# A change to a kernel

A Trainium2 kernel in raw Bass. Each change is traced through the code before it is run; then its result is given, and at the end why.

## The inputs

From the reference program:

~~~python
kernel_name = 'mk_dlrm_tower_d1_rec_r8_184d38'
~~~

The reference program's inputs, by name, type and shape:

~~~text
dense_ctx: float32 [1024, 16]
ids: int32 [1024, 39]
tbl_0: float32 [1000, 16]
tbl_1: float32 [1000, 16]
tbl_2: float32 [1250, 16]
tbl_3: float32 [125000, 16]
tbl_4: float32 [1000, 16]
tbl_5: float32 [125000, 16]
tbl_6: float32 [12500, 16]
tbl_7: float32 [1250, 16]
tbl_8: float32 [125000, 16]
tbl_9: float32 [1000, 16]
tbl_10: float32 [1250, 16]
tbl_11: float32 [12500, 16]
tbl_12: float32 [12500, 16]
tbl_13: float32 [125000, 16]
tbl_14: float32 [12500, 16]
tbl_15: float32 [12500, 16]
tbl_16: float32 [1250, 16]
tbl_17: float32 [1250, 16]
tbl_18: float32 [1000, 16]
tbl_19: float32 [1250, 16]
tbl_20: float32 [12500, 16]
tbl_21: float32 [12500, 16]
tbl_22: float32 [1250, 16]
tbl_23: float32 [12500, 16]
tbl_24: float32 [1250, 16]
tbl_25: float32 [1000, 16]
tbl_26: float32 [1000, 16]
tbl_27: float32 [125000, 16]
tbl_28: float32 [125000, 16]
tbl_29: float32 [125000, 16]
tbl_30: float32 [1000, 16]
tbl_31: float32 [12500, 16]
tbl_32: float32 [125000, 16]
tbl_33: float32 [12500, 16]
tbl_34: float32 [1250, 16]
tbl_35: float32 [125000, 16]
tbl_36: float32 [12500, 16]
tbl_37: float32 [125000, 16]
tbl_38: float32 [1250, 16]
W_top1: float32 [272, 512]
b_top1: float32 [512]
W_top2: float32 [512, 256]
b_top2: float32 [256]
W_top3: float32 [256, 1]
L0_rec_W0: float32 [1521, 128]
L0_rec_W1: float32 [2496, 128]
L0_rec_W2: float32 [2496, 128]
L0_rec_b0: float32 [128]
L0_rec_b1: float32 [128]
L0_rec_b2: float32 [128]
~~~

## The kernel

This version passes the check below. Parts that the changes do not touch are left out, as marked.

~~~python
from contextlib import ExitStack
import numpy as np
import concourse.bass as bass
from concourse import mybir
F32 = mybir.dt.float32
F32R = mybir.dt.float32r
I32 = mybir.dt.int32
U32 = mybir.dt.uint32
ALU = mybir.AluOpType
ACT = mybir.ActivationFunctionType
AX = mybir.AxisListType
P = 128
FIELDS = 39
FP = 40
D = 16
BATCH = 1024
GROUPS = BATCH // P
K = 4
CHUNKS = GROUPS * K
B = P // K
N = D * B
E = P // B
GATHERS = FP // E
HALF = GATHERS // 2 * D
S = 128
H = 64
QI, QN = 5, 8
RJ, RN = 4, 16
PAIR_TILES = QI * RJ
ROT, ROWS0 = 3, 3 * FP
FAR = 23
TILES0 = (4, 3)
AGAIN = 25
# ... lines 34 to 44 stand in the diff
    def __init__(self, g, k, first=None):
        self.g, self.k = g, k
        self.c = K * g + k
        self.edge = self.c if isinstance(self.c, int) else None
        self.like = Chunk(first, k) if first is not None else self
def count_before(sizes, layer, chunk):
    a, b, c = sizes
    step = chunk.c + layer - 2
    if chunk.edge is None or 0 <= chunk.edge + layer - 2 <= CHUNKS - 3:
        return 2 * a + b + (a + b + c) * step + (0, a, a + b)[layer]
    if step < 0:
        return (step + 2) * a + (0, a, 0)[layer]
    full = 2 * a + b + (a + b + c) * (CHUNKS - 2)
    return full + (step - (CHUNKS - 2)) * (b + c) + (0, 0, b if step == CHUNKS - 2 else 0)[layer]
def plain_no(layer, chunk, op):
# ... lines 60 to 65 stand in the diff
    ctx = ExitStack()
    with ctx:
        def sb(name, shape, dt=F32):
            return ctx.enter_context(nc.sbuf_tensor(name, shape, dt))
        def ps(name, shape):
            return ctx.enter_context(nc.psum_tensor(name, shape, F32))
        def sem(name):
            return ctx.enter_context(nc.semaphore(name))
        x_rows = nc.dram_tensor("x_rows", (GROUPS, K, FP + AGAIN, N), F32).ap()
        h_rows = [nc.dram_tensor(f"h{n}_rows", (GROUPS, K, H, N), F32).ap() for n in (1, 2)]
# ... lines 76 to 84 stand in the diff
        bt2 = sb("bt2", [P, T2])
        dense_y = sb("dense_y", [33, BATCH])
# ... lines 87 to 93 stand in the diff
        xt = sb("xt", [HALF, 2, 2, E, B])
        lx = sb("lx", [ROWS0, 2, N])
        ly = sb("ly", [ROWS0, 4, N])
        xa = sb("xa", [P, 2, QI, N])
        hb = [sb(f"hb{n}", [P, RJ, N]) for n in (1, 2)]
        zp = sb("zp", [P, PLAIN_RING, 4, N])
        zs = sb("zs", [P, SPLIT_RING, 4, N])
        zh = sb("zh", [P, SPLIT_RING, 4, N], F32R)
        zl = sb("zl", [P, SPLIT_RING, 4, N], F32R)
        hst = sb("hst", [P, N])
        r01 = sb("r01", [P, K, N])
        r2 = sb("r2", [P, K, N])
        sum01 = sb("sum01", [P, K, B])
        sum2 = sb("sum2", [P, K, B])
# ... lines 108 to 116 stand in the diff
        mlp_loaded = sem("mlp_loaded")
        w0_folded = sem("w0_folded")
        w_high = sem("w_high")
        w_low = sem("w_low")
        ident_zeroed = sem("ident_zeroed")
        ident_made = sem("ident_made")
        ids_loaded = sem("ids_loaded")
        starts_loaded = sem("starts_loaded")
        index_ready = sem("index_ready")
        gathered = [sem(f"gathered{k}") for k in range(K)]
        x_transposed = sem("x_transposed")
        xt_copied = sem("xt_copied")
        x_stored = [sem(f"x_stored{i}") for i in range(2)]
        l0_loaded = [sem(f"l0_loaded{i}") for i in range(2)]
        xa_loaded = [sem(f"xa_loaded{i}") for i in range(2)]
        hb_loaded = [sem(f"hb{n}_loaded") for n in (1, 2)]
        plain_ready = sem("plain_ready")
# ... lines 134 to 140 stand in the diff
        h_stored = [sem(f"h{n}_stored") for n in (1, 2)]
        r01_summed = sem("r01_summed")
        r2_summed = sem("r2_summed")
        mlp1_done = sem("mlp1_done")
        h1_ready = sem("h1_ready")
        mlp2_done = sem("mlp2_done")
        h2_ready = sem("h2_ready")
        mlp3_done = sem("mlp3_done")
        y_ready = sem("y_ready")
        y_stored = sem("y_stored")
        block = ctx.enter_context(nc.Block())
        def loop_chunk(g, j):
            return Chunk(g + j // K, j % K, j // K)
        def loop_step(g, j):
            return [loop_chunk(g, j + ahead) for ahead in (2, 1, 0)]
        def edge_chunk(c):
            return Chunk(c // K, c % K) if 0 <= c < CHUNKS else None
        def edge_step(c):
            return [edge_chunk(x) for x in (c + 2, c + 1, c)]
        AFTER_LOOP = range(K * (GROUPS - 1) + 1, CHUNKS)
        def window(view, steps):
            return bass.AP(view.tensor, view.offset, steps)
        MLP = [(wt1, "wt1"), (wt1d, "wt1d"), (wt2, "wt2"), (wt3, "wt3"), (bt1, "bt1"), (bt2, "bt2"),
# ... lines 164 to 169 stand in the diff
        def hb_of(layer, x):
# ... lines 171 to 177 stand in the diff
        def _(sp):
            def load_weights(n):
                sp.dma_start(raw[n], flat(io[f"w{n}"][:, 0:SPLIT_COUNT[n]])).then_inc(w_loaded[n], 16)
                sp.dma_start(wp12[n - 1][:], io[f"w{n}"][:, SPLIT_COUNT[n]:]).then_inc(wp_loaded[n - 1], 16)
            def load_l0(x):
                sp.wait_ge(x_stored[x.k % 2], STORES * 16 * (2 * x.g + x.k // 2 + 1))
                lx, ly = l0_operands(x)
                for c in range(ROT):
                    sp.dma_start(lx[FP * c:FP * (c + 1)],
                                 window(x_rows[x.g, x.k], [[N, FP], [FAR * N, 2], [1, N]])).then_inc(l0_loaded[x.k % 2], 16)
                    sp.dma_start(ly[FP * c:FP * (c + 1)],
                                 window(x_rows[x.g, x.k, c:c + 1], [[N, FP], [ROT * N, 4], [1, N]])
                                 ).then_inc(l0_loaded[x.k % 2], 16)
            def load_xa(x, i):
                sp.dma_start(xa[:, x.k % 2, i], window(x_rows[x.g, x.k, i:i + 1], [[0, RN], [QI * N, QN], [1, N]])
                             ).then_inc(xa_loaded[x.k % 2], 16)
            def load_hb(layer, x):
                sp.wait_ge(h_stored[layer - 1], 16 * (x.c + 1))
                sp.dma_start(hb_of(layer, x)[:], window(h_rows[layer - 1][x.g, x.k],
                                                      [[RJ * N, RN], [0, QN], [1, RJ * N]])
                             ).then_inc(hb_loaded[layer - 1], 16)
            def used(layer, x, op):
                sp.wait_ge(plain_ready, plain_no(layer, x, op) + 1)
            def step(now, after):
                x0, x1, x2 = now
                n0, n1, n2 = after
                if n0:
# ... lines 205 to 213 stand in the diff
                            load_xa(n1, i)
                if n2:
                    if x2 and n2.edge != CHUNKS - 1:
                        used(2, x2, QI - 1)
                    elif n2.edge == CHUNKS - 1:
# ... lines 219 to 233 stand in the diff
            load_weights(2)
            step((None, c0, None), (None, c1, c0))
# ... lines 236 to 242 stand in the diff
            for c in AFTER_LOOP:
# ... lines 244 to 281 stand in the diff
            nc.vector.tensor_tensor(raw[0], raw[0], w0b[:, TILES0[0] * S:], ALU.add).then_inc(w0_folded, 1)
            nc.vector.tensor_tensor(flat(wp0[:]), flat(wp0[:]), w0b[:, 0:TILES0[0] * S], ALU.add).then_inc(w0_folded, 1)
            def low_weights(layer):
                rows = ROWS0 if layer == 0 else P
                tiles = slice(SPLIT_TILE[layer], SPLIT_TILE[layer] + SPLIT_COUNT[layer])
                dve.wait_ge(w_high, layer + 1)
# ... lines 288 to 300 stand in the diff
                    dve.wait_ge(plain_used, n - PLAIN_RING + 1)
                a, b = operands(layer, x, op)
                out = z_slot(zp, plain_no(layer, x.like, op) % PLAIN_RING, layer, op)
                nc.vector.tensor_tensor(out, a, b, ALU.mult).then_inc(plain_ready, 1)
# ... lines 305 to 319 stand in the diff
                                        ALU.add).then_inc(done, 1)
            def pair01(x):
                dve.wait_ge(acc_copied, acc_no(1, x) + 1)
                sum_positions(sum01, r01, x, 2, r01_summed)
            def sum_last2(x, count=2):
                dve.wait_ge(acc_copied, acc_no(2, x) + 1)
# ... lines 326 to 369 stand in the diff
            step(edge_step(-2))
            step(edge_step(-1))
            step(edge_step(0))
            with dve.Fori(0, GROUPS - 1) as g:
                for j in range(1, K + 1):
                    step(loop_step(g, j), odd=j % 2 == 1, before2=loop_chunk(g, j - 1))
            for c in AFTER_LOOP:
                step(edge_step(c), odd=c % 2 == 1, before2=edge_chunk(c - 1))
            for c in (CHUNKS - 2, CHUNKS - 1):
                sum_last2(edge_chunk(c), 1)
        @block.tensor
        def _(pe):
            def transpose(x):
                pe.wait_ge(gathered[x.k], 16 * GATHERS * (x.g + 1))
                if x.edge is None or x.edge >= 2:
                    pe.wait_ge(xt_copied, x.c - 1)
                columns = xg[:, x.k].rearrange("p m d -> p (m d)")
                for half in range(2):
                    last = nc.tensor.transpose(xt_ps[x.k % 2][0:HALF, half, :],
                                               columns[:, half * HALF:(half + 1) * HALF], ident[:])
                last.then_inc(x_transposed, 1)
            def layer_ops(layer, x, ops):
                rows = ROWS0 if layer == 0 else P
                a = acc_no(layer, x)
                out = acc[acc_no(layer, x.like) % ACC_RING][:]
                for op in ops:
                    first, final = op == ORDER[layer][0], op == ORDER[layer][-1]
                    if first and (x.edge is None or a >= ACC_RING):
                        pe.wait_ge(acc_copied, a - ACC_RING + 1)
                    tiles = TILES0[op] if layer == 0 else RJ
                    if op in PLAIN_OPS[layer]:
# ... lines 401 to 411 stand in the diff
                        for j in range(tiles):
                            high, low = ws[0:rows, 0, t0 + j, :], ws[0:rows, 1, t0 + j, :]
                            zhj, zlj = zh[0:rows, slot, j, :], zl[0:rows, slot, j, :]
                            passes += [(low, zhj), (high, zlj), (high, zhj)]
                        used = split_used
                    for n, (w, z) in enumerate(passes):
                        last = nc.tensor.matmul(out, w, z, start=(first and n == 0),
                                                stop=(final and n == len(passes) - 1))
                    last.then_inc(used, 1)
            def mlp1(g):
                pe.wait_ge(mlp_loaded, 16 * len(MLP))
                pe.wait_ge(r01_summed, 2 * (g + 1))
                pe.wait_ge(r2_summed, 2 * (g + 1) + (1 if isinstance(g, int) else 0))
                for t in range(T1):
                    m = slice(t * P, (t + 1) * P)
                    nc.tensor.matmul(h1_ps[:, t, :], wt1[:, 0, m], flat(sum01[:]), start=True, stop=False)
                    nc.tensor.matmul(h1_ps[:, t, :], wt1[:, 1, m], flat(sum2[:]), start=False, stop=False)
                    last = nc.tensor.matmul(h1_ps[:, t, :], wt1d[:, m], dense[:, bass.ds(g * P, P)],
                                            start=False, stop=True)
                last.then_inc(mlp1_done, 1)
            def mlp2(g):
                pe.wait_ge(h1_ready, g + 1)
                for t in range(T2):
                    for s in range(T1):
                        last = nc.tensor.matmul(h2_ps[:, t, :], wt2[:, s, t * P:(t + 1) * P], h1[:, s, :],
                                                start=(s == 0), stop=(s == T1 - 1))
                last.then_inc(mlp2_done, 1)
            def mlp3(g):
                pe.wait_ge(h2_ready, g + 1)
                for s in range(T2):
                    last = nc.tensor.matmul(h2_ps[0:1, 2, :], wt3[:, s:s + 1], h2[:, s, :],
                                            start=(s == 0), stop=(s == T2 - 1))
                last.then_inc(mlp3_done, 1)
            def step(now, ahead, group_done=None):
                x0, x1, x2 = now
                early = ahead and ahead.edge == 2
                if early:
                    transpose(ahead)
                if x0:
                    layer_ops(0, x0, ORDER[0])
                if ahead and not early:
# ... lines 453 to 471 stand in the diff
            pe.wait_ge(w0_folded, 2)
            for c in (-2, -1, 0):
                layer = c + 2
                if layer < 2:
                    pe.wait_ge(w_low, layer + 1)
# ... lines 477 to 488 left out
        def _(act):
            def high(layer, x, op):
                n = split_no(layer, x, op)
                slot = split_no(layer, x.like, op) % SPLIT_RING
                rows, tiles = (ROWS0, TILES0[op]) if layer == 0 else (P, RJ)
                if x.edge is None or n >= SPLIT_RING:
# ... lines 495 to 500 stand in the diff
                act.wait_ge(x_transposed, x.c + 1)
                nc.scalar.copy(xt[:, x.k % 2], xt_ps[x.k % 2][0:HALF]).then_inc(xt_copied, 1)
                act.wait_ge(xt_copied, x.c + 1)
                for start, half, es in ((0, 0, E), (0, 1, E), (FP, 0, 3), (FP, 1, 2)):
                    row = start + half * GATHERS // 2
                    act.dma_start(window(x_rows[x.g, x.k, row:row + 1], [[B, HALF], [GATHERS * N, es], [1, B]]),
                                  xt[:, x.k % 2, half, 0:es]).then_inc(x_stored[x.k % 2], 16)
            def relu(out, in_, col):
                rows = slice(out.start_partition(), out.start_partition() + out.shape[0])
                return nc.scalar.activation(out, in_, ACT.Relu, bias=bias[rows, col:col + 1])
            def hidden(layer, x, src, rows):
                n = count_before([1, 1, 0], layer, x)
# ... lines 513 to 516 left out
            def out0(x):
                act.wait_ge(split_used, split_no(0, x, 1) + 1)
                src = acc[acc_no(0, x.like) % ACC_RING]
                if x.edge == 1:
                    act.wait_ge(h_stored[0], 16)
                hidden(0, x, src, low_rows)
                if x.k % 2 == 0 and (x.edge is None or x.edge >= K):
# ... lines 524 to 535 stand in the diff
                act.wait_ge(mlp1_done, g + 1)
                for t in range(T1):
                    last = nc.scalar.activation(h1[:, t, :], h1_ps[:, t, :], ACT.Relu, bias=bt1[:, t:t + 1])
                last.then_inc(h1_ready, 1)
            def mlp2(g):
                act.wait_ge(mlp2_done, g + 1)
                for t in range(T2):
                    last = nc.scalar.activation(h2[:, t, :], h2_ps[:, t, :], ACT.Relu, bias=bt2[:, t:t + 1])
                last.then_inc(h2_ready, 1)
# ... lines 545 to 575 stand in the diff
                    mlp2(group_done)
                    mlp3(group_done)
            def high_weights(layer):
                rows = ROWS0 if layer == 0 else P
                tiles = slice(SPLIT_TILE[layer], SPLIT_TILE[layer] + SPLIT_COUNT[layer])
                if layer == 0:
                    act.wait_ge(w0_folded, 1)
# ... lines 583 to 602 stand in the diff
            mlp3(GROUPS - 1)
            act.wait_ge(y_ready, GROUPS)
            act.dma_start(io["out"], y).then_inc(y_stored, 16)
            act.wait_ge(y_stored, 16)
def tile_rows0(W):
    Wp = np.zeros((FP, FP, S), W.dtype)
    Wp[:FIELDS, :FIELDS] = W.reshape(FIELDS, FIELDS, S)
    ab, ba = np.zeros((2, ROWS0, sum(TILES0), S), W.dtype)
    t = 0
    for u, tiles in enumerate(TILES0):
# ... lines 613 to 625 left out
def kernel(**inputs):
    import concourse.bacc as bacc
    from concourse.bass_utils import run_bass_kernel_spmd
    a = {name: np.asarray(v) for name, v in inputs.items()}
    direct_first = np.r_[H:S, 0:H]
    w0a, w0b = tile_rows0(a["L0_rec_W0"])
    top1 = a["W_top1"]
# ... lines 633 to 640 stand in the diff
        "w1": tile_rows12(a["L0_rec_W1"], direct_first),
        "w2": tile_rows12(a["L0_rec_W2"], np.arange(S)),
        "wt1": np.stack([np.concatenate([top1[H:S], top1[0:H]]), top1[S:2 * S]], axis=1),
        "wt1d": top1[2 * S:],
        "wt2": a["W_top2"].reshape(T1, P, M2).transpose(1, 0, 2),
        "wt3": a["W_top3"].reshape(T2, P).T,
        "bias": np.stack([a["L0_rec_b0"], a["L0_rec_b1"][direct_first], a["L0_rec_b2"]], axis=1),
# ... lines 648 to 653 left out
    io = {name: nc.dram_tensor("in_" + name, v.shape, mybir.dt.from_np(v.dtype), kind="ExternalInput").ap()
          for name, v in arrays.items()}
    io["out"] = nc.dram_tensor("out_y", (1, BATCH), F32, kind="ExternalOutput").ap()
# ... lines 657 to 659 left out
~~~

## The check

Each version is built for the chip and then run in the instruction-level simulator with its race detector on. The run must end, and the outputs must be finite and agree with the reference within bounds. A version can fail by a data race, a semaphore race, a deadlock, NaN or inf, wrong values, a read of memory that it has not written, or a refusal by the build. The simulator fills memory that was never written with NaN and refuses most reads of bytes that still belong to an earlier tile.

## Change 1, to the kernel above

~~~diff
--- before.py
+++ after.py
@@ -34,11 +34,13 @@
 M1, M2 = 512, 256
 T1, T2 = M1 // P, M2 // P
 DENSE = 16
-SPLIT_OPS = ((1,), (0, 1), (0, 1))
-PLAIN_OPS = ((0,), (2, 3, 4), (2, 3, 4))
-ORDER = ((0, 1), (2, 0, 3, 1, 4), (2, 0, 3, 1, 4))
-PLAIN_RING, SPLIT_RING, ACC_RING = 4, 2, 4
-SPLIT_COUNT = (TILES0[1], 2 * RJ, 2 * RJ)
+SPLIT_OPS = ((1,), (0, 1, 2), (0, 1, 2))
+PLAIN_OPS = ((0,), (3, 4), (3, 4))
+MADE = ((1, 0), (0, 1, 3, 2, 4), (0, 1, 3, 2, 4))
+ORDER = ((0, 1), (3, 0, 1, 4, 2), (3, 0, 1, 4, 2))
+POOL_OPS, DVE_OPS = ((1,), (0, 2), (0, 2)), ((), (1,), (1,))
+PLAIN_RING, SPLIT_RING, ACC_RING, A_RING = 4, 2, 4, 2
+SPLIT_COUNT = (TILES0[1], RJ * len(SPLIT_OPS[1]), RJ * len(SPLIT_OPS[2]))
 SPLIT_TILE = (0, SPLIT_COUNT[0], SPLIT_COUNT[0] + SPLIT_COUNT[1])
 SPLIT_TILES = sum(SPLIT_COUNT)
 class Chunk:
@@ -60,6 +62,25 @@
     return count_before([len(x) for x in PLAIN_OPS], layer, chunk) + PLAIN_OPS[layer].index(op)
 def split_no(layer, chunk, op):
     return count_before([len(x) for x in SPLIT_OPS], layer, chunk) + SPLIT_OPS[layer].index(op)
+def a_no(layer, chunk, op):
+    return count_before([len(x) for x in MADE], layer, chunk) + MADE[layer].index(op)
+def low_no(layer, chunk, op):
+    a, b, c = (len(x) for x in POOL_OPS)
+    early = 2 * a + b
+    if chunk.edge is not None and chunk.edge + layer - 2 < 0:
+        return "dve", split_no(layer, chunk, op)
+    if op in POOL_OPS[layer]:
+        return "pool", count_before((a, b, c), layer, chunk) + POOL_OPS[layer].index(op) - early
+    return "dve", count_before([len(x) for x in DVE_OPS], layer, chunk) + DVE_OPS[layer].index(op) + early
+def split_back(layer, chunk, op, back):
+    of_step = [(n, i) for n in range(3) for i in SPLIT_OPS[n]]
+    at = of_step.index((layer, op)) - back
+    step = chunk.c + layer - 2 - (at < 0)
+    n, i = of_step[at % len(of_step)]
+    other = Chunk(0, 0)
+    other.c = step + 2 - n
+    other.edge = other.c if isinstance(other.c, int) else None
+    return n, other, i
 def acc_no(layer, chunk):
     return count_before([1, 1, 1], layer, chunk)
 def build(nc, io):
@@ -76,9 +97,10 @@
         wp0 = sb("wp0", [ROWS0, TILES0[0], S])
         wp12 = [sb(f"wp{n}", [P, RJ * len(PLAIN_OPS[n]), S]) for n in (1, 2)]
         ws = sb("ws", [P, 2, SPLIT_TILES, S], F32R)
-        wt1 = sb("wt1", [P, 2, M1])
+        wt12 = sb("wt12", [P, 2 * M1 + T1 * M2])
+        wt1 = wt12[:, 0:2 * M1].rearrange("p (a m) -> p a m", a=2)
         wt1d = sb("wt1d", [DENSE, M1])
-        wt2 = sb("wt2", [P, T1, M2])
+        wt2 = wt12[:, 2 * M1:].rearrange("p (a m) -> p a m", a=T1)
         wt3 = sb("wt3", [P, T2])
         bias = sb("bias", [P, 3])
         bt1 = sb("bt1", [P, T1])
@@ -87,7 +109,7 @@
         dense = dense_y[0:DENSE, :]
         y = dense_y[32:33, :]
         ident = sb("ident", [P, P])
-        ids = sb("ids", [P, K, GATHERS], I32)
+        ids = sb("ids", [P, CHUNKS + 1, GATHERS], I32)
         table_start = sb("table_start", [P, GATHERS], I32)
         index = sb("index", [P, K, GATHERS], I32)
         xg = sb("xg", [P, K, GATHERS, D])
@@ -108,9 +130,12 @@
         h1 = sb("h1", [P, T1, P])
         h2 = sb("h2", [P, T2, P])
         acc = [ps(f"acc{k}", [P, N]) for k in range(ACC_RING)]
-        xt_ps = [ps(f"xt_ps{i}", [P, 2, P]) for i in range(2)]
-        h1_ps = ps("h1_ps", [P, T1, P])
-        h2_ps = ps("h2_ps", [P, 4, P])
+        xt_both = ps("xt_ps", [P, 2, 2, P])
+        xt_ps = [xt_both[:, i] for i in range(2)]
+        a_ps = [ps(f"a_ps{k}", [P, N]) for k in range(A_RING)]
+        h_ps = ps("h_ps", [P, 4, P])
+        h1_ps = h_ps
+        h2_ps = h_ps
         w_loaded = [sem(f"w{n}_loaded") for n in range(3)]
         wp_loaded = [sem(f"wp{n}_loaded") for n in (1, 2)]
         bias_loaded = sem("bias_loaded")
@@ -134,7 +159,8 @@
         plain_used = sem("plain_used")
         split_product = sem("split_product")
         high_ready = sem("high_ready")
-        split_ready = sem("split_ready")
+        low_ready = {"dve": sem("low_by_dve"), "pool": sem("low_by_pool")}
+        a_ready = sem("a_ready")
         split_used = sem("split_used")
         acc_copied = sem("acc_copied")
         h_copied = sem("h_copied")
@@ -164,6 +190,8 @@
                (dense, "dense")]
         def flat(ap):
             return ap.rearrange("p a s -> p (a s)")
+        def z_slot(ring, n, layer, op=None):
+            return ring[0:ROWS0, n, 0:TILES0[op], :] if layer == 0 else ring[:, n]
         STORES = 4
         def l0_operands(x):
             return (r2[0:ROWS0, 0:2, :], hb[1][0:ROWS0]) if x.edge == 1 else (lx[:], ly[:])
@@ -171,7 +199,7 @@
             if layer == 1 and x.edge == 1:
                 return r2
             return hb[0] if x.edge == CHUNKS - 1 else hb[layer - 1]
-        raw = [flat((zp[:, 2], zp[:, 1], wt1[:])[layer])[0:ROWS0 if layer == 0 else P, 0:SPLIT_COUNT[layer] * S]
+        raw = [(flat(zp[:, 2]), flat(zp[:, 1]), wt12[:])[layer][0:ROWS0 if layer == 0 else P, 0:SPLIT_COUNT[layer] * S]
                for layer in range(3)]
         w0b = flat(zp[0:ROWS0, 3])[:, 0:7 * S]
         @block.sync
@@ -205,9 +233,9 @@
                     used(0, x0, 0)
                     load_l0(n0)
                 if n1:
-                    used(1, x1, 2 if n1.edge == 1 else QI - 1)
+                    used(1, x1, 3 if n1.edge == 1 else 4)
                     load_hb(1, n1)
-                    for op, free in ((2, (0, 2)), (3, (1, 3)), (4, (4,))):
+                    for op, free in ((3, (0, 1, 3)), (4, (2, 4))):
                         if x2:
                             used(2, x2, op)
                         for i in free:
@@ -219,15 +247,16 @@
                         used(1, x1, QI - 1)
                     load_hb(2, n2)
             c0, c1 = Chunk(0, 0), Chunk(0, 1)
+            sp.dma_start(ids[:], io["ids"]).then_inc(ids_loaded, 16)
             sp.dma_start(raw[0], flat(io["w0a"][:, TILES0[0]:])).then_inc(w_loaded[0], 16)
             sp.dma_start(flat(wp0[:]), flat(io["w0a"][:, 0:TILES0[0]])).then_inc(w_loaded[0], 16)
             sp.dma_start(w0b, flat(io["w0b"])).then_inc(w_loaded[0], 16)
             sp.dma_start(bias[:], io["bias"]).then_inc(bias_loaded, 16)
             load_weights(1)
             load_l0(c0)
-            load_l0(c1)
             for i in range(QI):
                 load_xa(c0, i)
+            load_l0(c1)
             load_hb(1, c0)
             used(0, c1, 0)
             load_l0(Chunk(0, 2))
@@ -236,7 +265,7 @@
             step(edge_step(0), edge_step(1))
             sp.wait_ge(w_low, 3)
             for dst, name in MLP:
-                sp.dma_start(dst[:] if dst is not dense else dst, io[name]).then_inc(mlp_loaded, 16)
+                sp.dma_start(dst if name in ("wt1", "wt2", "dense") else dst[:], io[name]).then_inc(mlp_loaded, 16)
             with sp.Fori(0, GROUPS - 1) as g:
                 for j in range(1, K + 1):
                     step(loop_step(g, j), loop_step(g, j + 1))
@@ -244,38 +273,60 @@
                 step(edge_step(c), edge_step(c + 1))
         @block.gpsimd
         def _(pool):
-            def load_ids(g):
-                pool.dma_start(ids[:], io["ids"][g]).then_inc(ids_loaded, 16)
-            def make_index():
-                nc.gpsimd.tensor_tensor(index[:], ids[:], table_start[:].unsqueeze(1).to_broadcast([P, K, GATHERS]),
-                                        ALU.add).then_inc(index_ready, 1)
-            def gather():
-                for k in range(K):
-                    for m in range(GATHERS):
-                        nc.gpsimd.indirect_dma_start(
-                            xg[:, k, m, :], None, io["table"],
-                            bass.IndirectOffsetOnAxis(index[:, k, m:m + 1].bitcast(U32), 0)
-                        ).then_inc(gathered[k], 16)
-            load_ids(0)
-            pool.dma_start(table_start[:], io["table_start"]).then_inc(starts_loaded, 16)
+            def make_index(x, c):
+                nc.gpsimd.tensor_tensor(index[:, x.k], ids[:, c], table_start[:], ALU.add).then_inc(index_ready, 1)
+            def gather(k, ms):
+                for m in ms:
+                    nc.gpsimd.indirect_dma_start(
+                        xg[:, k, m, :], None, io["table"],
+                        bass.IndirectOffsetOnAxis(index[:, k, m:m + 1].bitcast(U32), 0)
+                    ).then_inc(gathered[k], 16)
+            def low(layer, x, op):
+                slot = split_no(layer, x.like, op) % SPLIT_RING
+                n = low_no(layer, x, op)[1]
+                pool.wait_ge(high_ready, split_no(layer, x, op) + 1)
+                nc.gpsimd.tensor_tensor(z_slot(zl, slot, layer, op), z_slot(zs, slot, layer, op), z_slot(zh, slot, layer, op).bitcast(F32),
+                                        ALU.subtract).then_inc(low_ready["pool"], 1)
+            def step(now, ahead):
+                x0, x1, x2 = now
+                if ahead:
+                    pool.wait_ge(x_transposed, ahead.c - K + 1)
+                    make_index(ahead, bass.ds(ahead.c, 1))
+                if x0:
+                    low(0, x0, 1)
+                if x1:
+                    low(1, x1, 0)
+                    if ahead:
+                        pool.wait_ge(index_ready, ahead.c + 1)
+                    low(1, x1, 2)
+                    if ahead:
+                        gather(ahead.k, range(5))
+                low(2, x2, 0)
+                if ahead:
+                    gather(ahead.k, range(5, GATHERS))
+                low(2, x2, 2)
             nc.gpsimd.memset(ident[:], 0.0).then_inc(ident_zeroed, 1)
             pool.wait_ge(ident_zeroed, 1)
             nc.gpsimd.affine_select(out=ident[:], in_=ident[:], compare_op=ALU.not_equal, fill=1.0, base=0,
                                     pattern=[[-1, P]], channel_multiplier=1).then_inc(ident_made, 1)
             pool.wait_ge(starts_loaded, 16)
             pool.wait_ge(ids_loaded, 16)
-            make_index()
-            pool.wait_ge(index_ready, 1)
+            for c in range(K):
+                make_index(edge_chunk(c), c)
+            pool.wait_ge(index_ready, K)
+            for c in range(K):
+                gather(c, range(GATHERS))
+            pool.wait_ge(x_transposed, 1)
+            make_index(edge_chunk(K), K)
+            pool.wait_ge(index_ready, K + 1)
+            gather(0, range(GATHERS))
+            step(edge_step(0), None)
             with pool.Fori(0, GROUPS - 1) as g:
-                gather()
-                load_ids(g + 1)
-                for k in range(K):
-                    pool.wait_ge(gathered[k], 16 * GATHERS * (g + 1))
-                pool.wait_ge(ids_loaded, 16 * (g + 2))
-                make_index()
-                pool.wait_ge(index_ready, g + 2)
-                pool.wait_ge(x_transposed, K * (g + 1))
-            gather()
+                for j in range(1, K + 1):
+                    step(loop_step(g, j), loop_chunk(g, j + K))
+            for c in AFTER_LOOP:
+                step(edge_step(c), None)
+            pool.wait_ge(gathered[0], 16 * GATHERS * (GROUPS + 1))
         @block.vector
         def _(dve):
             dve.wait_ge(w_loaded[0], 16 * 3)
@@ -288,13 +339,12 @@
                 nc.vector.tensor_tensor(flat(ws[0:rows, 1, tiles]), raw[layer],
                                         flat(ws[0:rows, 0, tiles]).bitcast(F32), ALU.subtract).then_inc(w_low, 1)
             def operands(layer, x, op):
+                dve.wait_ge(a_ready, a_no(layer, x, op) + 1)
+                a = a_ps[a_no(layer, x.like, op) % A_RING]
                 if layer == 0:
                     tiles = TILES0[op]
-                    lx, ly = l0_operands(x)
-                    return (lx[:, op:op + 1, :].to_broadcast([ROWS0, tiles, N]), ly[:, 4 - tiles:4, :])
-                return xa[:, x.k % 2, op:op + 1, :].to_broadcast([P, RJ, N]), hb_of(layer, x)[:]
-            def z_slot(ring, n, layer, op=None):
-                return ring[0:ROWS0, n, 0:TILES0[op], :] if layer == 0 else ring[:, n]
+                    return a[0:ROWS0].unsqueeze(1).to_broadcast([ROWS0, tiles, N]), l0_operands(x)[1][:, 4 - tiles:4, :]
+                return a[:].unsqueeze(1).to_broadcast([P, RJ, N]), hb_of(layer, x)[:]
             def plain(layer, x, op):
                 n = plain_no(layer, x, op)
                 if x.edge is None or n >= PLAIN_RING:
@@ -305,15 +355,16 @@
             def split(layer, x, op):
                 n = split_no(layer, x, op)
                 if x.edge is None or n >= SPLIT_RING:
-                    dve.wait_ge(split_ready, n - SPLIT_RING + 1)
+                    maker, made = low_no(*split_back(layer, x, op, SPLIT_RING))
+                    dve.wait_ge(low_ready[maker], made + 1)
                 a, b = operands(layer, x, op)
                 out = z_slot(zs, split_no(layer, x.like, op) % SPLIT_RING, layer, op)
                 nc.vector.tensor_tensor(out, a, b, ALU.mult).then_inc(split_product, 1)
             def low(layer, x, op):
                 n = split_no(layer, x.like, op) % SPLIT_RING
                 dve.wait_ge(high_ready, split_no(layer, x, op) + 1)
-                nc.vector.tensor_tensor(z_slot(zl, n, layer, op), z_slot(zs, n, layer, op),
-                                        z_slot(zh, n, layer, op).bitcast(F32), ALU.subtract).then_inc(split_ready, 1)
+                nc.vector.tensor_tensor(z_slot(zl, n, layer, op), z_slot(zs, n, layer, op), z_slot(zh, n, layer, op).bitcast(F32),
+                                        ALU.subtract).then_inc(low_ready["dve"], 1)
             def sum_positions(out, r, x, count, done):
                 chunks = slice(x.k + 1 - count, x.k + 1)
                 nc.vector.tensor_reduce(out[:, chunks], r[:, chunks].rearrange("p k (d b) -> p k b d", b=B), AX.X,
@@ -326,44 +377,43 @@
                 sum_positions(sum2, r2, x, count, r2_summed)
             def step(now, odd=False, before2=None):
                 x0, x1, x2 = now
+                here = x2 is None
                 if x0:
                     dve.wait_ge(l0_loaded[x0.k % 2], 16 * 2 * ROT * (2 * x0.g + x0.k // 2 + 1))
-                    if x0.edge == 0:
-                        plain(0, x0, 0)
-                        split(0, x0, 1)
-                    else:
-                        split(0, x0, 1)
-                        plain(0, x0, 0)
-                if x0 and x0.edge == 1:
-                    low(0, x0, 1)
-                if x1:
-                    dve.wait_ge(xa_loaded[x1.k % 2], 16 * QI * (2 * x1.g + x1.k // 2 + 1))
-                    dve.wait_ge(hb_loaded[0], 16 * (x1.c + 1))
-                    split(1, x1, 0)
-                if x0 and x0.edge != 1:
-                    low(0, x0, 1)
+                    split(0, x0, 1)
+                    plain(0, x0, 0)
+                    if here:
+                        low(0, x0, 1)
                 if odd:
                     pair01(x2)
                 if x1:
-                    plain(1, x1, 2)
+                    dve.wait_ge(hb_loaded[0], 16 * (x1.c + 1))
+                    split(1, x1, 0)
                     split(1, x1, 1)
-                    low(1, x1, 0)
+                    if here:
+                        low(1, x1, 0)
                     plain(1, x1, 3)
                     low(1, x1, 1)
-                    if before2 and not odd:
-                        sum_last2(before2)
+                    split(1, x1, 2)
                     plain(1, x1, 4)
+                    if here:
+                        low(1, x1, 2)
                 if x2 and x2.edge == 0:
                     low_weights(2)
                 if x2:
                     dve.wait_ge(hb_loaded[1], 16 * (x2.c + 1))
                     split(2, x2, 0)
-                    plain(2, x2, 2)
+                    if before2 and not odd:
+                        sum_last2(before2)
                     split(2, x2, 1)
-                    low(2, x2, 0)
+                    if here:
+                        low(2, x2, 0)
                     plain(2, x2, 3)
                     low(2, x2, 1)
+                    split(2, x2, 2)
                     plain(2, x2, 4)
+                    if here:
+                        low(2, x2, 2)
             low_weights(0)
             low_weights(1)
             dve.wait_ge(w_low, 2)
@@ -401,11 +451,12 @@
                         pe.wait_ge(plain_ready, plain_no(layer, x, op) + 1)
                         slot = plain_no(layer, x.like, op) % PLAIN_RING
                         w = wp0 if layer == 0 else wp12[layer - 1]
-                        t0 = 0 if layer == 0 else RJ * (op - 2)
+                        t0 = 0 if layer == 0 else RJ * (op - 3)
                         passes = [(w[:, t0 + j, :], zp[0:rows, slot, j, :]) for j in range(tiles)]
                         used = plain_used
                     else:
-                        pe.wait_ge(split_ready, split_no(layer, x, op) + 1)
+                        maker, low = low_no(layer, x, op)
+                        pe.wait_ge(low_ready[maker], low + 1)
                         slot = split_no(layer, x.like, op) % SPLIT_RING
                         t0 = SPLIT_TILE[layer] + (0 if layer == 0 else RJ * op)
                         passes = []
@@ -453,19 +504,14 @@
                     transpose(ahead)
                 if x1:
                     layer_ops(1, x1, ORDER[1])
-                if group_done is not None:
-                    mlp1(group_done)
                 if x2 and x2.edge == 0:
                     pe.wait_ge(w_low, 3)
                     pe.wait_ge(wp_loaded[1], 16)
                 if x2:
-                    layer_ops(2, x2, ORDER[2][:2])
-                    if group_done is not None:
-                        mlp2(group_done)
-                    layer_ops(2, x2, ORDER[2][2:3])
-                    if group_done is not None:
-                        mlp3(group_done)
-                    layer_ops(2, x2, ORDER[2][3:])
+                    for n, op in enumerate(ORDER[2]):
+                        layer_ops(2, x2, (op,))
+                        if group_done is not None and n < 3:
+                            (mlp1, mlp2, mlp3)[n](group_done)
             pe.wait_ge(ident_made, 1)
             transpose(edge_chunk(0))
             transpose(edge_chunk(1))
@@ -495,6 +541,24 @@
                     act.wait_ge(split_used, n - SPLIT_RING + 1)
                 act.wait_ge(split_product, n + 1)
                 nc.scalar.copy(zh[0:rows, slot, 0:tiles], zs[0:rows, slot, 0:tiles]).then_inc(high_ready, 1)
+            def made(x):
+                layer, chunk, op = x
+                if op in PLAIN_OPS[layer]:
+                    act.wait_ge(plain_ready, plain_no(*x) + 1)
+                else:
+                    act.wait_ge(split_product, split_no(*x) + 1)
+            def copy_a(x):
+                layer, chunk, op = x
+                slot = a_ps[a_no(layer, chunk.like, op) % A_RING]
+                if op == MADE[layer][0]:
+                    if layer == 0:
+                        act.wait_ge(l0_loaded[chunk.k % 2], 16 * 2 * ROT * (2 * chunk.g + chunk.k // 2 + 1))
+                    elif layer == 1:
+                        act.wait_ge(xa_loaded[chunk.k % 2], 16 * QI * (2 * chunk.g + chunk.k // 2 + 1))
+                if layer == 0:
+                    nc.scalar.copy(slot[0:ROWS0], l0_operands(chunk)[0][:, op]).then_inc(a_ready, 1)
+                else:
+                    nc.scalar.copy(slot[:], xa[:, chunk.k % 2, op]).then_inc(a_ready, 1)
             def copy_xt(x):
                 if x.edge is None or x.edge >= 2:
                     act.wait_ge(x_stored[x.k % 2], STORES * 16 * (2 * x.g + x.k // 2))
@@ -524,12 +588,12 @@
                     act.wait_ge(r01_summed, 2 * x.g + x.k // 2 - 1)
                 relu(r01[high_rows, x.k, :], src[high_rows, :], 0).then_inc(acc_copied, 1)
             def out1(x):
-                act.wait_ge(plain_used, plain_no(1, x, QI - 1) + 1)
+                act.wait_ge(split_used, split_no(1, x, ORDER[1][-1]) + 1)
                 src = acc[acc_no(1, x.like) % ACC_RING]
                 hidden(1, x, src, high_rows)
                 relu(r01[low_rows, x.k, :], src[low_rows, :], 1).then_inc(acc_copied, 1)
             def out2(x):
-                act.wait_ge(plain_used, plain_no(2, x, QI - 1) + 1)
+                act.wait_ge(split_used, split_no(2, x, ORDER[2][-1]) + 1)
                 relu(r2[:, x.k, :], acc[acc_no(2, x.like) % ACC_RING][:], 2).then_inc(acc_copied, 1)
             def mlp1(g):
                 act.wait_ge(mlp_loaded, 16 * len(MLP))
@@ -545,31 +609,36 @@
             def mlp3(g):
                 act.wait_ge(mlp3_done, g + 1)
                 nc.scalar.copy(y[:, bass.ds(g * P, P)], h2_ps[0:1, 2, :]).then_inc(y_ready, 1)
-            def step(now, ahead, before2=None, group_done=None):
+            def products(now):
+                return [(layer, x, op) for layer, x in enumerate(now) if x for op in MADE[layer]]
+            def step(now, after, ahead, before2=None, group_done=None):
                 x0, x1, x2 = now
-                early = ahead and ahead.edge == 2
-                if early:
+                here, there = products(now), products(after)[:A_RING]
+                wait_for_load = x2 is None
+                if ahead and ahead.edge == 2:
                     copy_xt(ahead)
-                if x0:
-                    high(0, x0, 1)
-                if early:
-                    out0(x0)
-                if x1:
-                    high(1, x1, 0)
-                if before2:
-                    out2(before2)
-                if x1:
-                    high(1, x1, 1)
-                if early:
+                for n, x in enumerate(here):
+                    layer, chunk, op = x
+                    if n + A_RING < len(here) + (0 if wait_for_load else len(there)):
+                        made(x)
+                        copy_a((here + there)[n + A_RING])
+                    if op in SPLIT_OPS[layer]:
+                        high(layer, chunk, op)
+                    if n == 0 and x2 and x2.edge == 0:
+                        out1(x2)
+                    if before2 and (layer, op) == (1 if x1 else 2, 2):
+                        out2(before2)
+                    if x0 and (layer, op) == ((2, 1) if x2 else (0, 0)):
+                        out0(x0)
+                        if ahead and ahead.edge != 2:
+                            copy_xt(ahead)
+                if x2 is None and x1:
                     high_weights(2)
-                if x0 and not early:
-                    out0(x0)
-                if ahead and not early:
-                    copy_xt(ahead)
-                if x2:
-                    high(2, x2, 0)
-                    high(2, x2, 1)
-                if x1:
+                if wait_for_load:
+                    for n, x in enumerate(there):
+                        made(here[len(here) - A_RING + n])
+                        copy_a(x)
+                if x1 and x1.edge != 0:
                     out1(x1)
                 if group_done is not None:
                     mlp1(group_done)
@@ -583,20 +652,23 @@
                 else:
                     act.wait_ge(w_loaded[layer], 16)
                 nc.scalar.copy(flat(ws[0:rows, 0, tiles]), raw[layer]).then_inc(w_high, 1)
+            act.dma_start(table_start[:], io["table_start"]).then_inc(starts_loaded, 16)
             high_weights(0)
             high_weights(1)
             act.wait_ge(bias_loaded, 16)
             copy_xt(edge_chunk(0))
             copy_xt(edge_chunk(1))
-            step(edge_step(-2), None)
-            step(edge_step(-1), edge_chunk(2))
-            step(edge_step(0), edge_chunk(3))
+            for x in products(edge_step(-2)):
+                copy_a(x)
+            step(edge_step(-2), edge_step(-1), None)
+            step(edge_step(-1), edge_step(0), edge_chunk(2))
+            step(edge_step(0), edge_step(1), edge_chunk(3))
             with act.Fori(0, GROUPS - 1) as g:
                 for j in range(1, K + 1):
-                    step(loop_step(g, j), loop_chunk(g, j + 3), loop_chunk(g, j - 1),
+                    step(loop_step(g, j), loop_step(g, j + 1), loop_chunk(g, j + 3), loop_chunk(g, j - 1),
                          group_done=g if j == K else None)
             for c in AFTER_LOOP:
-                step(edge_step(c), edge_chunk(c + 3), edge_chunk(c - 1))
+                step(edge_step(c), edge_step(c + 1), edge_chunk(c + 3), edge_chunk(c - 1))
             out2(edge_chunk(CHUNKS - 1))
             mlp1(GROUPS - 1)
             mlp2(GROUPS - 1)
@@ -633,8 +705,8 @@
     tables = [a[f"tbl_{f}"] for f in range(FIELDS)]
     starts = np.cumsum([0, *(len(t) for t in tables)]).astype(np.int32)
     arrays = {
-        "ids": np.pad(a["ids"], ((0, 0), (0, FP - FIELDS))).reshape(GROUPS, K, B, E, GATHERS)
-                 .transpose(0, 3, 2, 1, 4).reshape(GROUPS, P, K, GATHERS),
+        "ids": np.pad(a["ids"], ((0, B), (0, FP - FIELDS))).reshape(CHUNKS + 1, B, E, GATHERS)
+                 .transpose(2, 1, 0, 3).reshape(P, CHUNKS + 1, GATHERS),
         "table_start": np.repeat(starts.reshape(E, GATHERS), B, axis=0),
         "table": np.concatenate([*tables, np.zeros((1, D), tables[0].dtype)]),
         "w0a": w0a, "w0b": w0b,
~~~

### Trace

1. Hunks in order.
- Constants: three split ops and two plain ops in layers 1 and 2; `MADE`, new `ORDER`, `POOL_OPS`, `DVE_OPS`, `A_RING = 2`; `SPLIT_COUNT` = (3, 12, 12), `SPLIT_TILES` 19 to 27.
- New counters `a_no`, `low_no`, `split_back`.
- `wt1`, `wt2` become views of `wt12`; `wp12` 12 to 8 tiles; `ws` grows.
- `ids` holds 33 chunks.
- PSUM: `xt_both` holds both `xt_ps`; new `a_ps`; `h1_ps = h2_ps = h_ps`.
- `split_ready` replaced by `low_ready["dve"/"pool"]`; new `a_ready`.
- `z_slot` moves; `raw[2]` is `wt12`.
- SP: new `used` ops, `ids` load, `load_l0(c1)` later.
- Pool: per-chunk index and gather, `low` subtracts.
- DVE: operand `a` from `a_ps`, new order.
- PE: `t0`, `low_ready` waits, MLP between layer 2 ops.
- ACT: `made`, `copy_a`, new `step`, `table_start` load.
- Host: `ids` layout.

2. PSUM banks: `acc` 4, `xt_both` 2·2·128·4 = 2048 B = 1, `a_ps` 2, `h_ps` 1. Total 8, which fits. The sharing is examined in steps 7 and 8.

3. SBUF growth: `ws` +8192 B, `wp12` −4096 B, `ids` (33−4)·10·4 = +1160 B; net +5256 B.
Sum in bytes: wp0 2048, wp12 8192, ws 27648, wt12 8192, wt1d 2048, wt3/bias/bt1/bt2 44, dense_y 4096, ident 512, ids 1320, table_start 40, index 160, xg 2560, xt 2048, lx 4096, ly 8192, xa 20480, hb 16384, zp 32768, zs/zh/zl 49152, hst 2048, r01/r2 16384, sums 1024, h1 2048, h2 1024.
Total 212508 B against about 212,800 B: about 300 B spare, enough for modest padding.

4. `raw[1]`: `flat(zp[:, 1])` is 2048 columns, slice 12·128 = 1536 fits; `raw[2]` takes 1536 of 2048 in `wt12`. The MLP load into `wt12` follows `sp.wait_ge(w_low, 3)`. Plain slot 1 is first written at step −1, after `dve.wait_ge(w_low, 2)`. All three close.

5. Low counters. `early` = 2·1+2 = 4. Step −2 gives dve low 0; step −1 gives split numbers 1 (layer 0), 2, 3, 4. That is a = 1, b = 3 split ops: 2a+b = 5 early DVE lows, numbered 0..4 by `split_no`. Does `early` = 4 disagree?
For steady DVE lows: `count_before((0,1,1), 1, chunk)` at step 0 = 0+1+0+0 = 1, index 0, + 4 = 5. The sixth DVE low has number 5, so it agrees.
Pool: `count_before((1,2,2), 0, ·)` at step 0 = 4, −4 = 0. Pool's first `low(0, x0, 1)` is number 0. Consistent.
Step −1 DVE order: low(0,1), low(1,0), low(1,1), low(1,2) matches numbers 1..4.

6. `split_back` at the edges. Step 0, split(0,c2,1), n = 5: at = −2, step −1, `of_step[5]` = (2,1), `other.c` = −1. The true predecessor is split 3 = (1, c0, 1). `low_no`: edge −1+2−2 < 0, so "dve", `split_no(2, −1, 1)`: step −1 branch gives 1·1+0+1 = 2, so the wait is `low_by_dve >= 3`, covering lows 0..2 only. Split 5 writes `zs` slot 1, last read by low 3 (DVE, `low(1,x1,1)`) and by ACT `high` 3.
Does something else cover it? DVE has waited `high_ready >= 5` in `low(1,x1,2)`, so ACT's read is ordered. The read by DVE low 3 is same-engine: `split(1,c0,2)` (n = 4) waits `low_no(split 2)` → ≥3, not 4. Through `a_ready`: the copy for step 0 product 0 follows `made(here[5])` = split_product for (1,c0,2), n = 4, which DVE issued after low 3. The PSUM page of the Trainium skill gives VectorE's queue as strict FIFO, and split 4's completion reaches split 5 through ACT. This write-after-read is likely covered but not by a direct wait. Split 6 overwrites slot 0 after low 4: back gives (2,−1,2) → 3, wait ≥4, one short again; low 4 is a same-engine read two instructions earlier, with ACT's `made` on split 5, which was issued after low 4, gating `a_ready` for product 2. Covered the same way; possible race only.

7. `xt_both` in one bank. PE `transpose(x)` writes `xt_ps[x.k % 2]` after `pe.wait_ge(xt_copied, x.c - 1)`, a wait that only edge chunks 0 and 1 skip (`x.edge is None or x.edge >= 2`). That wait was built for two banks: it orders against copy c−2, not copy c−1.
Prologue on PE: `transpose(edge_chunk(0))` then `transpose(edge_chunk(1))`, the second waiting only on `gathered[1]`. On ACT: `copy_xt(0)` waits `x_transposed >= 1` and reads `xt_ps[0][0:HALF]`, partitions 0..79. Transpose 1 writes `xt_ps[1][0:HALF]`, partitions 0..79, columns 256..511 of the same bank.
Does any semaphore order ACT's read of chunk 0 with PE's write of chunk 1? PE waits on no `xt_copied` there; `gathered[1]` comes from Pool gathers issued before Pool's `x_transposed` wait and carries nothing from ACT. ACT's copy waits on `x_transposed >= 1` only, not 2. The two are unordered. The PSUM page of the Trainium skill states that two engines on one bank × quadrant collide even on disjoint columns, raising `PSUM_COLLISION`. In the passing version each `xt_ps` was its own bank. This is a bank conflict in the prologue.
Transpose 2 waits `xt_copied >= 1`, and also `w_low`, unordered with copy 1 by those lines alone; lines 477 to 488 are left out.

8. `h_ps` shared. PE `mlp2` waits `h1_ready`, after ACT's reads of `h1_ps`; `mlp3` waits `h2_ready`. Next `mlp1(g+1)` against ACT's `mlp3(g)` read of column block 2: PE's layer ops of later steps wait on `low_ready`, which follows ACT `high` calls issued after that copy; that copy's `y_ready` is not waited on by PE, so the order rests on ACT's FIFO. A weaker, later suspicion.

9. `a_ps` ring: `copy_a` of product n+2 follows `made(x)` for product n, and DVE waits `a_ready`. DVE order matches `MADE` (split 1, plain 0; then 0, 1, 3, 2, 4). One PSUM input per `tensor_tensor`, fp32 write by ACT: legal.

10. Pool: `make_index` for `ahead` waits `x_transposed >= ahead.c − 3`, so chunk `ahead.c − 4` has been gathered and transposed. Loop `ahead` runs 5..32, `ids` index 32 is the padded chunk; final wait `gathered[0]` = 16·10·9 matches chunks 0, 4, …, 32. Pool's operands are SBUF only. `ids[:, bass.ds(c,1)]` has an extra unit dimension against `index[:, k]`; the Trainium skill does not say whether the builder accepts it.

11. Weighing. The space fits by about 300 B and the banks number 8, so a refusal is possible but not shown. The first fault in program order is step 7: ACT's read of chunk 0's transpose and PE's write of chunk 1's transpose share one bank and quadrants with no semaphore between them, on every schedule. The short waits of step 6 and the `h_ps` reuse come later and are weaker. The forecast is a data race, as a PSUM bank conflict; a pass requires that the detector ignore disjoint columns in a bank and accept the FIFO-based orders.

Verdict before the run: it fails with a data race (chance of passing: 35 in 100).

### Result

The version failed with a data race.

~~~text
PsumBankConflict: PSUM bank conflict (core 0): PE WRITE(xt_ps) and the earlier Activation READ(xt_ps) both use PSUM bank 4, partitions 0-31, and nothing orders them: the earlier instruction is Activation instruction #4 and engine PE is only synchronized with Activation instructions through #0.
Prior Instruction I-2813 : ACT TensorCopy wait:S[x_transposed]>=1 out=[dt.float32@xt_set:[[512, 80], [1, 256]]] in=[dt.float32@xt_ps_set:[[512, 80], [1, 256]]]  update:S[xt_copied]++1
Current Instruction I-1613 :  PE Matmult wait:S[gathered1]>=160 out=[dt.float32@xt_ps_set+256:[[512, 80], [1, 128]]] in=[dt.float32@ident_set:[[128, 128], [1, 128]], dt.float32@xg_set+160:[[640, 128], [1, 80]]] start_tensor_calc=True stop_tensor_calc=True is_transpose=True tile_size=(128, 128) tile_position=(0, 0) 
~~~

## Trying a fix

Step 7 found it: PE's chunk 1 `Matmult`, waiting only on `gathered1`, meets Activation #4's chunk 0 read in bank 4. Every transpose must await the previous copy. Separately, `split_back` miscounts steps lacking layers: `split(2, x2, 0)` for chunk 31 awaits its own later low; enumeration mends it.

~~~diff
--- before.py
+++ after.py
@@ -75,4 +75,8 @@
 def split_back(layer, chunk, op, back):
     of_step = [(n, i) for n in range(3) for i in SPLIT_OPS[n]]
+    if chunk.edge is not None:
+        made = [(n, Chunk(c // K, c % K), i) for s in range(-2, CHUNKS) for n, i in of_step
+                for c in (s + 2 - n,) if 0 <= c < CHUNKS]
+        return made[split_no(layer, chunk, op) - back]
     at = of_step.index((layer, op)) - back
     step = chunk.c + layer - 2 - (at < 0)
@@ -432,6 +436,6 @@
             def transpose(x):
                 pe.wait_ge(gathered[x.k], 16 * GATHERS * (x.g + 1))
-                if x.edge is None or x.edge >= 2:
-                    pe.wait_ge(xt_copied, x.c - 1)
+                if x.edge is None or x.edge >= 1:
+                    pe.wait_ge(xt_copied, x.c)
                 columns = xg[:, x.k].rearrange("p m d -> p (m d)")
                 for half in range(2):
~~~

Transpose c now follows copy c−1, and copy c follows transpose c, so the shared bank alternates. ACT reaches each earlier copy without needing the waiting transpose, so no cycle appears. At chunk 31 the old `split_back` demanded `low_by_dve` 68, supplied only later by DVE itself; the enumerated predecessor gives 67. Loop counts stay unchanged. The remaining risk is an ordering in left-out lines or in the shared `h_ps`; a pass is likelier than not. Chance of passing: 77 in 100.

The patched version passed the check.

The check passes; no chip ran the patched version. The waits cure the bank conflict and end the overlap between a transpose and the previous copy, so the second slot of `xt_both` buys no overlap. No run tested the `split_back` hunk alone. "Loop counts stay unchanged" holds of `split_back` alone: in the loop the `xt_copied` wait rises from `x.c - 1` to `x.c`. "no cycle appears" rested partly on left-out PE lines. Step −1 needed the `split_back` mend too.

## Why change 1 failed

In the passing kernel each `xt_ps` was its own PSUM tensor in its own bank, which protected a wait two copies behind, or none for chunk 1. In a shared bank the rule of the Trainium skill, "PSUM — Partial Sum Buffer", decides: two engines on one bank × quadrant collide even at disjoint columns. A chip would be harmed too: if the accesses overlap in time, that page gives `PSUM_COLLISION` and wrong read data.

The trace in hindsight. Step 7 decided it and named the reported pair, by the right cause.

Its clause that `gathered[1]` "carries nothing from ACT" is too wide: Pool waits `starts_loaded`, which ACT's `table_start` DMA raises. That DMA is issued before the copy of chunk 0 and does not order the copy, so the finding stands. Step 8 says "that copy's `y_ready` is not waited on by PE" without seeing all PE lines.

Step 6's short waits recount correctly (≥3 and ≥4, each one short); the patched version enumerates the splits for edge chunks, so it lacks them, and whether they fail alone is not run. Step 6 miscounts one distance: low 4 stands three DVE instructions before split 6 (split 5 and `plain(0, x0, 0)` lie between), not two.

It also missed an earlier case. At step −1, `split(1, x1, 0)` has n = 2, `split_back` returns layer 2, chunk −2, op 2, and `low_no` gives 2, so DVE waits `low_by_dve >= 3` when it has issued only two lows and no other engine raises that semaphore. By reading, that wait never ends, so step 11's conditions for a pass are not sufficient. The bank conflict was reported first, and the patched `split_back` turns this wait into `low_by_dve >= 1`. The try found the like fault at chunk 31, which step 6 missed as well.

The shared `h_ps` stands in the patched version, which the check accepts. The build accepted the 212508 B total and the `ids[:, c]` operand.

To carry over. When PSUM buffers are merged into one bank, recheck every wait between any two of TensorE, ScalarE and VectorE that use the same quadrant of it, reads and writes alike, prologue included. A wait that lags by two slots, or is skipped for the second chunk, no longer keeps the engines apart on that bank × quadrant. A formula that steps back through a ring by a fixed number of places also needs checking at steps where some layers are absent.
